# A change to a kernel

A Trainium2 kernel in Tile for eight cores. Each change is traced through the code before it is run; then its result is given, and at the end why.

## The reference

~~~python
import numpy as np
import jax
import jax.numpy as jnp
def _softmax(x, axis=-1):
    return jax.nn.softmax(x, axis=axis)
def _gelu(x):
    return jax.nn.gelu(x, approximate=True)
def _silu(x):
    return jax.nn.silu(x)
def _sigmoid(x):
    return jax.nn.sigmoid(x)
def _layernorm(x, axis=-1, eps=1e-05):
    m = jnp.mean(x, axis=axis, keepdims=True)
    v = jnp.var(x, axis=axis, keepdims=True)
    return (x - m) / jnp.sqrt(v + eps)
def _scatter_add(tgt, idx, src, axis=0):
    return tgt.at[idx].add(src)
def _segment_sum(src, seg, n):
    return jax.ops.segment_sum(src, seg, n)
kernel_name = 'mk_adj_resnorm_d2_adj_r2_9b1f3f'
def setup_float32(seed: int=0):
    np.random.seed(seed)
    _w = jnp.asarray
    def _rec_inputs():
        import jax
        import jax.numpy as jnp
        _gk = jax.random.key(0)
        x = -0.000125 + 0.9999 * jax.random.normal(jax.random.fold_in(_gk, 1), (8, 1024, 256), jnp.float32)
        _a = jax.random.bernoulli(jax.random.fold_in(_gk, 2), 0.0078125, (1024, 1024))
        _af = _a.astype(jnp.float32)
        adj = _af
        return (x, adj)
    x, adj = _rec_inputs()
    def _L0_gnn_setup():
        import jax, jax.numpy as jnp
        import numpy as np
        ALPHA = 0.2
        key = jax.random.key(0)
        k0, k1, k2, k3 = jax.random.split(key, 4)
        B, N, C, F = (64, 512, 256, 256)
        x = jax.random.normal(k0, (B, N, C), dtype=jnp.float32)
        W = jax.random.normal(k1, (C, F), dtype=jnp.float32) * (1.414 / np.sqrt(C + F))
        a = jax.random.normal(k2, (2 * F, 1), dtype=jnp.float32) * (1.414 / np.sqrt(2 * F + 1))
        beta = jnp.ones((1,), dtype=jnp.float32)
        mask = (jax.random.uniform(k3, (N, N)) < 0.3).astype(jnp.float32)
        return {'x': x, 'W': W, 'a': a, 'beta': beta, 'mask': mask}
    _L0_gnn_all = _L0_gnn_setup()
    _L0_gnn_in = {k: v for k, v in _L0_gnn_all.items() if k in ('W', 'a', 'beta')}
    del _L0_gnn_all
    def _L1_gnn_setup():
        import jax, jax.numpy as jnp
        import numpy as np
        B, N, D, T = (64, 128, 256, 3)
        def _lin(v, W, b):
            return jnp.einsum('...i,oi->...o', v, W) + b
        key = jax.random.key(0)
        ks = jax.random.split(key, 12)
        s2 = 1.0 / np.sqrt(2 * D)
        s1 = 1.0 / np.sqrt(D)
        return {'x': jax.random.normal(ks[0], (B, N, D), jnp.float32), 'in_mat': jax.random.uniform(ks[1], (N, N), jnp.float32) / N, 'out_mat': jax.random.uniform(ks[2], (N, N), jnp.float32) / N, 'w3_w': jax.random.normal(ks[3], (D, 2 * D), jnp.float32) * s2, 'w3_b': jnp.zeros((D,), jnp.float32), 'u3_w': jax.random.normal(ks[4], (D, D), jnp.float32) * s1, 'u3_b': jnp.zeros((D,), jnp.float32), 'w4_w': jax.random.normal(ks[5], (D, 2 * D), jnp.float32) * s2, 'w4_b': jnp.zeros((D,), jnp.float32), 'w5_w': jax.random.normal(ks[6], (D, 2 * D), jnp.float32) * s2, 'w5_b': jnp.zeros((D,), jnp.float32), 'u5_w': jax.random.normal(ks[7], (D, D), jnp.float32) * s1, 'u5_b': jnp.zeros((D,), jnp.float32)}
    _L1_gnn_all = _L1_gnn_setup()
    _L1_gnn_in = {k: v for k, v in _L1_gnn_all.items() if k in ('w3_w', 'w3_b', 'u3_w', 'u3_b', 'w4_w', 'w4_b', 'w5_w', 'w5_b', 'u5_w', 'u5_b')}
    del _L1_gnn_all
    return {'x': x, 'adj': adj, 'L0_gnn_W': _L0_gnn_in['W'], 'L0_gnn_a': _L0_gnn_in['a'], 'L0_gnn_beta': _L0_gnn_in['beta'], 'L1_gnn_w3_w': _L1_gnn_in['w3_w'], 'L1_gnn_w3_b': _L1_gnn_in['w3_b'], 'L1_gnn_u3_w': _L1_gnn_in['u3_w'], 'L1_gnn_u3_b': _L1_gnn_in['u3_b'], 'L1_gnn_w4_w': _L1_gnn_in['w4_w'], 'L1_gnn_w4_b': _L1_gnn_in['w4_b'], 'L1_gnn_w5_w': _L1_gnn_in['w5_w'], 'L1_gnn_w5_b': _L1_gnn_in['w5_b'], 'L1_gnn_u5_w': _L1_gnn_in['u5_w'], 'L1_gnn_u5_b': _L1_gnn_in['u5_b']}
def reference_float32(x, adj, L0_gnn_W, L0_gnn_a, L0_gnn_beta, L1_gnn_w3_w, L1_gnn_w3_b, L1_gnn_u3_w, L1_gnn_u3_b, L1_gnn_w4_w, L1_gnn_w4_b, L1_gnn_w5_w, L1_gnn_w5_b, L1_gnn_u5_w, L1_gnn_u5_b):
    import jax
    import jax.numpy as jnp
    def _L0_gnn_ref(x, W, a, beta, mask):
        import jax, jax.numpy as jnp
        import numpy as np
        ALPHA = 0.2
        F_ = W.shape[1]
        h = jnp.einsum('bnc,cf->bnf', x, W)
        a1, a2 = (a[:F_, 0], a[F_:, 0])
        s1 = jnp.einsum('bnf,f->bn', h, a1)
        s2 = jnp.einsum('bnf,f->bn', h, a2)
        e = jax.nn.leaky_relu(s1[:, :, None] + s2[:, None, :], negative_slope=ALPHA)
        e = e * mask[None, :, :]
        att = jax.nn.softmax(e, axis=2)
        h_prime = jnp.einsum('bij,bjf->bif', att, h)
        return jax.nn.elu(h_prime + beta * h)
    def _L1_gnn_ref(x, in_mat, out_mat, w3_w, w3_b, u3_w, u3_b, w4_w, w4_b, w5_w, w5_b, u5_w, u5_b):
        import jax, jax.numpy as jnp
        import numpy as np
        B, N, D, T = (64, 128, 256, 3)
        def _lin(v, W, b):
            return jnp.einsum('...i,oi->...o', v, W) + b
        h = x
        for _ in range(T):
            a_in = jnp.einsum('nm,bmd->bnd', in_mat, h)
            a_out = jnp.einsum('nm,bmd->bnd', out_mat, h)
            av = jnp.concatenate([a_in, a_out], axis=-1)
            z = jax.nn.sigmoid(_lin(av, w3_w, w3_b) + _lin(h, u3_w, u3_b))
            r = jax.nn.sigmoid(_lin(av, w4_w, w4_b) + _lin(h, u3_w, u3_b))
            hv = jnp.tanh(_lin(av, w5_w, w5_b) + _lin(r * h, u5_w, u5_b))
            h = (1.0 - z) * h + z * hv
        return h
    x = _layernorm(x + _L0_gnn_ref(x, L0_gnn_W, L0_gnn_a, L0_gnn_beta, adj), axis=-1)
    x = _layernorm(x + _L1_gnn_ref(x, adj, adj, L1_gnn_w3_w, L1_gnn_w3_b, L1_gnn_u3_w, L1_gnn_u3_b, L1_gnn_w4_w, L1_gnn_w4_b, L1_gnn_w5_w, L1_gnn_w5_b, L1_gnn_u5_w, L1_gnn_u5_b), axis=-1)
    return x
_drawn_inputs = setup_float32
def setup_float32(seed=0):
    import zlib
    import numpy as np
    out = dict(_drawn_inputs(seed))
    spreads = {'L1_gnn_w3_b': (0.0, 0.304),
     'L1_gnn_u3_b': (0.0, 0.285),
     'L1_gnn_w4_b': (0.0, 0.8),
     'L1_gnn_w5_b': (0.0, 0.1),
     'L1_gnn_u5_b': (0.0, 0.1)}
    factors = {'L0_gnn_a': 3.332}
    for name, (base, spread) in spreads.items():
        noise = np.random.default_rng([zlib.crc32(name.encode()), seed]).standard_normal(out[name].shape)
        drawn = base * np.exp(spread * noise) if base else spread * noise
        out[name] = jnp.asarray(drawn.astype(out[name].dtype))
    for name, factor in factors.items():
        out[name] = (out[name] * factor).astype(out[name].dtype)
    return out
def setup_inputs():
    return {k: jnp.asarray(v).astype(jnp.bfloat16) for k, v in setup_float32(0).items()}
def reference(**inputs):
    out = reference_float32(**{k: v.astype(jnp.float32) for k, v in inputs.items()})
    return jax.tree.map(lambda v: v.astype(jnp.bfloat16), out)
~~~

## The kernel

This version passes the check below. Lines that stand in the diff are not repeated here, as marked.

~~~python
from contextlib import ExitStack
import concourse.bass as bass
import concourse.tile as tile
from concourse import mybir
from concourse.kernels.custom_comms.operand import get_peer_info
from concourse.libnrt import ArmIdentity
from concourse.masks import make_identity
F32 = mybir.dt.float32
BF = mybir.dt.bfloat16
HF = mybir.dt.float16
AF = mybir.ActivationFunctionType
OP = mybir.AluOpType
ET = mybir.EngineType
P = 128
N = 1024
D = 256
# ... lines 17 to 23 stand in the diff
    nc = tc.nc
    x = ins["x"][0]
    adj = ins["adj"]
    out = outs[0]
    groups = [list(range(8))]
    with (
        tc.sbuf_pool(name="const", bufs=1) as cst,
        tc.sbuf_pool(name="state", bufs=1) as st,
# ... lines 32 to 71 stand in the diff
        adjT_own = cst.tile([P, T, P], BF, name="adjT_own")
        adjT = cst.tile([P, T, T, P], BF, name="adjT")
        wT = {k: cst.tile([P, 2, D], BF, name="wT_" + k) for k in ("w4", "u3", "d3", "w5", "u5")}
        xT = cst.tile([P, 2, N], BF, name="xT")
        hext = cst.tile([P, T, D], BF, name="hext")
        s1 = cst.tile([P, T], F32, name="s1")
        s1_02 = cst.tile([P, T], F32, name="s1_02")
        s2b08 = cst.tile([P, N], HF, name="s2b08")
        s2b02 = cst.tile([P, N], HF, name="s2b02")
# ... lines 81 to 321 stand in the diff
    def route(a):
        return get_peer_info(a.pa, at[a.logical - a.logical % 8].pa)
    for arm in tc.SwitchCoreId([ET.Pool], n=128):
        rank = arm.logical % 8
        if rank:
            to = route(arm)
            cc.remote_dma(ev[:, rank - 1], og[:], remote_sem=cc.sems[ci], pid=to.peer_pid, routing_id=to.peer_routing_id, dma_engine_mask=to.peer_dma_mask)
        else:
            total = sum(bin(route(at[arm.logical + r]).peer_dma_mask).count("1") for r in range(1, 8))
            cc.wait_entry_barrier(synchronizes=[ev[:]])
            cc.wait_inc(cc.sems[ci], total, acquire=[ev[:]])
def adj_mm(nc, acc, hn, adjT, t, k, c):
    nc.tensor.matmul(acc[k][c][:], hn[:, t, k * P:(k + 1) * P], adjT[:, 4 * c:4 * c + 4, t, :], start=t == 0, stop=t == T - 1)
def evac(nc, aT, acc, c):
    nc.scalar.copy(aT[0][c][:], acc[0][c][:])
    nc.vector.tensor_copy(aT[1][c][:], acc[1][c][:])
def rstd(nc, sm, srcs, ag, nhalf):
    n = len(srcs)
    bn = sm.tile([P, n, 6], F32, tag=f"bn{n}", name="bn")
    for q, src in enumerate(srcs):
        nc.vector.bn_stats(bn[:, q, :], src)
        nc.vector.bn_aggr(ag[:, q, :], bn[:, q, :])
    ve = sm.tile([P, n], F32, tag=f"ve{n}", name="ve")
    nc.gpsimd.tensor_scalar(ve[:], ag[:, :, 1], EPS, None, OP.add)
    rs = sm.tile([P, n], F32, tag=f"rs{n}", name="rs")
    nc.gpsimd.tensor_tensor(rs[:], ve[:], nhalf[:, 0:n], OP.pow)
    return rs
~~~

## The check

Each version is built for the chip and then run in the instruction-level simulator with its race detector on. The run must end, and the outputs must be finite and agree with the reference within bounds. A version can fail by a data race, a semaphore race, a deadlock, NaN or inf, wrong values, a read of memory that it has not written, or a refusal by the build. The simulator fills memory that was never written with NaN and refuses most reads of bytes that still belong to an earlier tile. Tile gives a tile its slot at its first write; tiles of one tag take their slots in the order in which the code first writes them, while other ready work may be reordered; a deadlock over slots is found when the kernel is built. The race detector takes semaphore waits and drains, with what follows from them, as order. Queue order serves between TensorE's matmuls and transposes, except in the row-tile case below; on another engine it does not order a compute instruction's write after an earlier compute instruction's read, whatever the distance. It also counts as data races, when nothing orders them, two engines on one PSUM bank and 32-partition quadrant, reads included; two matmuls from different row tiles of one tiling mode into one bank and quadrant; and two Pool instructions in which different Q7 cores both read or both write the same 16 partitions, the cores being counted from each operand's start partition. A wait on an engine's compute instruction covers its earlier compute instructions. Most reads of SBUF or PSUM bytes last written under another tensor's name are refused, padding included.

## Change 1, to the kernel above

~~~diff
--- before.py
+++ after.py
@@ -17,7 +17,7 @@
 T = 8
 H = 512
 EPS = 1e-5
-LAST_CHUNKS = [(0, 512), (512, 256), (768, 256)]
+LAST_CHUNKS = [(0, 256), (256, 256), (512, 256), (768, 256)]
 def input_shard_spec():
     return {"x": (("core_a", "core_b", "hbm"), None, None)}
 def kernel(tc, ins, outs):
@@ -32,40 +32,52 @@
         tc.sbuf_pool(name="work", bufs=2) as wk,
         tc.sbuf_pool(name="att", bufs=3) as at,
         tc.sbuf_pool(name="small", bufs=6) as sm,
+        tc.psum_pool(name="psb", bufs=2) as psB,
+        tc.psum_pool(name="psa", bufs=1) as psA,
+        tc.manual_schedule(engines={ET.PE, ET.DVE, ET.Activation, ET.Pool, ET.SP}),
+        ExitStack() as stack,
     ):
         x_nat = cst.tile([P, T, D], BF, name="x_nat")
         xr = x.rearrange("(t p) d -> p t d", p=P)
-        wext = cst.tile([P, 2, D + 1], BF, name="wext")
+        w_nat = cst.tile([P, 2, D], BF, name="w_nat")
         arow = cst.tile([P, 512], BF, name="arow")
+        nc.sync.dma_start(out=w_nat[:], in_=ins["L0_gnn_W"].rearrange("(k p) f -> p k f", p=P))
+        nc.sync.dma_start(out=arow[:], in_=ins["L0_gnn_a"].rearrange("f o -> o f").broadcast_to([P, 512]))
         nc.sync.dma_start(out=x_nat[:, 0:4], in_=xr[:, 0:4])
-        nc.scalar.dma_start(out=wext[:, :, 0:D], in_=ins["L0_gnn_W"].rearrange("(k p) f -> p k f", p=P))
-        nc.scalar.dma_start(out=arow[:], in_=ins["L0_gnn_a"].rearrange("f o -> o f").broadcast_to([P, 512]))
         nc.sync.dma_start(out=x_nat[:, 4:8], in_=xr[:, 4:8])
         adj_nat = [cst.tile([P, N], BF, name=f"adj{t}") for t in range(T)]
         nc.sync.dma_start(out=adj_nat[0][:], in_=adj[0:P, :])
+        beta = cst.tile([P, 1], BF, name="beta")
+        nc.sync.dma_start(out=beta[:], in_=ins["L0_gnn_beta"].rearrange("(o f) -> o f", o=1).broadcast_to([P, 1]))
         pid = nc.sync.partition_id()
         adj_own = cst.tile([P, N], BF, name="adj_own")
         nc.sync.dma_start(out=adj_own[:], in_=adj[bass.ds(pid * P, P), :])
-        for t in range(1, T):
-            nc.sync.dma_start(out=adj_nat[t][:], in_=adj[t * P:(t + 1) * P, :])
-        beta = cst.tile([P, 1], BF, name="beta")
-        nc.gpsimd.dma_start(out=beta[:], in_=ins["L0_gnn_beta"].rearrange("(o f) -> o f", o=1).broadcast_to([P, 1]))
-        braw = cst.tile([P, 5, 2], BF, name="braw")
-        for k, nm in enumerate(("L1_gnn_w3_b", "L1_gnn_u3_b", "L1_gnn_w4_b", "L1_gnn_w5_b", "L1_gnn_u5_b")):
-            nc.gpsimd.dma_start(out=braw[:, k, :], in_=ins[nm].rearrange("(o p) -> p o", p=P))
         wraw = {}
         for nm, w in (("L1_gnn_w4_w", 512), ("L1_gnn_u3_w", 256), ("L1_gnn_w5_w", 512), ("L1_gnn_u5_w", 256), ("L1_gnn_w3_w", 512)):
             wraw[nm] = cst.tile([P, 2, w], BF, name="raw_" + nm)
-            nc.sync.dma_start(out=wraw[nm][:], in_=ins[nm].rearrange("(o p) i -> p o i", p=P))
+        def load_adj(*ts):
+            for t in ts:
+                nc.sync.dma_start(out=adj_nat[t][:], in_=adj[t * P:(t + 1) * P, :])
+        def load_w(*nms):
+            for nm in nms:
+                nc.sync.dma_start(out=wraw[nm][:], in_=ins[nm].rearrange("(o p) i -> p o i", p=P))
+        load_adj(1)
+        load_w("L1_gnn_w4_w", "L1_gnn_u3_w")
+        load_adj(2)
+        load_w("L1_gnn_w5_w", "L1_gnn_u5_w", "L1_gnn_w3_w")
+        load_adj(3, 4, 5, 6, 7)
+        braw = cst.tile([P, 5, 2], BF, name="braw")
+        for k, nm in enumerate(("L1_gnn_w3_b", "L1_gnn_u3_b", "L1_gnn_w4_b", "L1_gnn_w5_b", "L1_gnn_u5_b")):
+            nc.sync.dma_start(out=braw[:, k, :], in_=ins[nm].rearrange("(o p) -> p o", p=P))
         ident = cst.tile([P, P], BF, name="ident")
         make_identity(nc, ident[:])
-        nident = cst.tile([P, P], BF, name="nident")
-        nc.vector.tensor_scalar(nident[:], ident[:], -1.0, None, OP.mult)
         warm = cst.tile([P, H], BF, name="warm")
         nc.vector.memset(warm[:], 0.0)
         nhalf = cst.tile([P, 4], F32, name="nhalf")
         nc.vector.memset(nhalf[:], -0.5)
+        nident = cst.tile([P, P], BF, name="nident")
         betaf = cst.tile([P, 1], F32, name="betaf")
+        dgb = cst.tile([P, P], BF, name="dgb")
         bias_r = cst.tile([P, 2], F32, name="bias_r")
         bias_z = cst.tile([P, 2], F32, name="bias_z")
         bias_h = cst.tile([P, 2], F32, name="bias_h")
@@ -81,241 +93,347 @@
         hN = [st.tile([P, T, D], BF, name=f"hN{s}") for s in range(3)]
         hT = [st.tile([P, 2, N], BF, name=f"hT{s}") for s in range(3)]
         every = [st.tile([P, 7, w // P, D], BF, name=f"every{i}") for i, (_, w) in enumerate(LAST_CHUNKS)]
+        wp = psB.tile([P, H], F32, tag="hp", name="wp")
+        for q in range(9):
+            nc.tensor.matmul(wp[:], warm[:, 0:P], warm[:], start=True, stop=True)
+        wa = cst.tile([P, 2, 2], F32, name="wa")
+        wa1 = cst.tile([P, 2], BF, name="wa1")
+        wa2b = cst.tile([P, 2, P], BF, name="wa2b")
+        for a in (1, 0):
+            for k in range(2):
+                scr = wk.tile([P, D], F32, name="scr")
+                nc.vector.tensor_tensor_reduce(scr[:], w_nat[:, k, :], arow[:, a * D:(a + 1) * D], 1.0, 0.0, OP.mult, OP.add, wa[:, k, a:a + 1])
+                if a:
+                    nc.vector.tensor_copy(wa2b[:, k, :], wa[:, k, 1:2].broadcast_to([P, P]))
+        nc.vector.tensor_copy(wa1[:], wa[:, :, 0])
+        for c in range(2):
+            px = psB.tile([P, 2, H], BF, tag="tr", name="px")
+            for k in range(2):
+                for q in range(4):
+                    nc.tensor.transpose(px[:, k, q * P:(q + 1) * P], x_nat[:, 4 * c + q, k * P:(k + 1) * P], ident[:])
+            nc.vector.tensor_copy(xT[:, 0, c * H:(c + 1) * H], px[:, 0, :])
+            nc.scalar.copy(xT[:, 1, c * H:(c + 1) * H], px[:, 1, :])
+        ps1 = psA.tile([P, T], F32, tag="acc11", name="ps1")
+        for c in range(2):
+            cs = slice(c * H, (c + 1) * H)
+            p2 = psB.tile([P, H], F32, tag="hp", name="p2")
+            for k in range(2):
+                nc.tensor.matmul(p2[:], wa2b[:, k, :], xT[:, k, cs], start=k == 0, stop=k == 1)
+            nc.vector.tensor_scalar(s2b08[:, cs], p2[:], 0.8, None, OP.mult)
+            nc.scalar.mul(s2b02[:, cs], p2[:], 0.2)
+            for t in range(4 * c, 4 * c + 4):
+                for k in range(2):
+                    nc.tensor.matmul(ps1[:, t:t + 1], xT[:, k, t * P:(t + 1) * P], wa1[:, k:k + 1], start=k == 0, stop=k == 1)
+        nc.vector.tensor_copy(s1[:], ps1[:])
+        nc.vector.tensor_scalar(s1_02[:], ps1[:], 0.2, None, OP.mult)
+        def x_times_w(i):
+            ph = psA.tile([P, 2, D], F32, tag=f"acc{i % 2}{i // 2 % 2}", name="ph")
+            for q in range(2):
+                for k in range(2):
+                    nc.tensor.matmul(ph[:, q, :], xT[:, k, (2 * i + q) * P:(2 * i + q + 1) * P], w_nat[:, k, :], start=k == 0, stop=k == 1)
+            nc.scalar.copy(hext[:, 2 * i:2 * i + 2, :], ph[:])
+        x_times_w(0)
+        x_times_w(1)
+        pt = psB.tile([P, T, P], BF, tag="tr", name="pt")
+        for mt in range(T):
+            nc.tensor.transpose(pt[:, mt, :], adj_own[:, mt * P:(mt + 1) * P], ident[:])
+        nc.scalar.copy(adjT_own[:], pt[:])
+        agc = ExitStack()
+        cc = agc.enter_context(tc.collective(replica_groups=groups, shared_outs=[adjT[:]], sems=1))
+        (ag_sem,) = cc.sems
+        ag_inc = cc.remote_dma_broadcast_einops(adjT[:], adjT_own[:], remote_sem=ag_sem, repeat="R p t n -> S p R t n")
+        ag_cc = cc
+        x_times_w(2)
+        nc.gpsimd.tensor_copy(betaf[:], beta[:])
+        nc.gpsimd.tensor_scalar(dgb[:], ident[:], betaf[:], None, OP.mult)
+        nc.gpsimd.tensor_scalar(nident[:], ident[:], -1.0, None, OP.mult)
+        spec = {
+            "w4": [("L1_gnn_w4_w", 0, 1), ("L1_gnn_w4_w", 1, 1)],
+            "u3": [("L1_gnn_u3_w", 0, 1)],
+            "w5": [("L1_gnn_w5_w", 0, 1), ("L1_gnn_w5_w", 1, 1)],
+            "u5": [("L1_gnn_u5_w", 0, 1)],
+            "d3": [("L1_gnn_w3_w", 0, 1), ("L1_gnn_w3_w", 1, 1), ("L1_gnn_w4_w", 0, -1), ("L1_gnn_w4_w", 1, -1)],
+        }
+        def weights(key, slot):
+            pw = psA.tile([P, 2, D], F32, tag=slot, name="pw")
+            terms = spec[key]
+            for ik in range(2):
+                for o in range(2):
+                    for q, (nm, half, sg) in enumerate(terms):
+                        nc.tensor.matmul(pw[:, ik, o * P:(o + 1) * P], wraw[nm][:, o, half * D + ik * P:half * D + (ik + 1) * P],
+                                         ident[:] if sg > 0 else nident[:], start=q == 0, stop=q == len(terms) - 1)
+            nc.scalar.copy(wT[key][:], pw[:])
+        es, nmxs, pes, dens, rdgs, peTs, hps, ags, rss, nbs = ({} for _ in range(10))
+        def leaky(t):
+            lk = at.tile([P, N], HF, name="lk")
+            nc.vector.tensor_scalar(lk[:], s2b08[:], s1[:, t:t + 1], s1_02[:, t:t + 1], OP.add, OP.max)
+            nc.vector.tensor_tensor(lk[:], lk[:], s2b02[:], OP.add)
+            es[t] = lk
+        def masked(t):
+            e = at.tile([P, N], F32, name="e", bufs=2)
+            mx = sm.tile([P, 1], F32, name="mx")
+            nc.vector.tensor_tensor_reduce(e[:], es[t][:], adj_nat[t][:], 1.0, -3.0e38, OP.mult, OP.max, mx[:])
+            nmx = sm.tile([P, 1], F32, name="nmx")
+            nc.gpsimd.tensor_scalar(nmx[:], mx[:], -1.0, None, OP.mult)
+            pe = at.tile([P, N], BF, name="pe")
+            den = sm.tile([P, 1], F32, name="den")
+            nc.scalar.activation(pe[:], e[:], AF.Exp, bias=nmx[:], accum_out=den[:])
+            pes[t], dens[t] = pe, den
+        def normaliser(t):
+            rden = sm.tile([P, 1], F32, name="rden")
+            nc.vector.reciprocal(rden[:], dens[t][:])
+            dg = at.tile([P, P], BF, name="dg")
+            nc.vector.tensor_scalar(dg[:], ident[:], rden[:], None, OP.mult)
+            rdgs[t] = dg
+        def turn(t):
+            peT = at.tile([P, T, P], BF, name="peT")
+            for c in range(2):
+                ptr = psB.tile([P, 4, P], F32, tag="tr", name="ptr")
+                for j in range(4):
+                    nc.tensor.matmul(ptr[:, j, :], pes[t][:, (4 * c + j) * P:(4 * c + j + 1) * P], rdgs[t][:], start=True, stop=True)
+                nc.scalar.copy(peT[:, 4 * c:4 * c + 4, :], ptr[:])
+            peTs[t] = peT
+        def attend(t):
+            hp = psB.tile([P, D], F32, tag="hp", name="hp")
+            nc.tensor.matmul(hp[:], dgb[:], hext[:, t, :], start=True, stop=False)
+            for j in range(T):
+                nc.tensor.matmul(hp[:], peTs[t][:, j, :], hext[:, j, :], start=False, stop=j == T - 1)
+            hps[t] = hp
+        def elu_parts(t):
+            m = at.tile([P, D], BF, name="m")
+            nc.scalar.activation(m[:], hps[t][:], AF.Relu, scale=-1.0)
+            ex = at.tile([P, D], BF, name="ex")
+            nc.scalar.activation(ex[:], m[:], AF.Exp, scale=-1.0)
+            rss[t] = (m, ex)
+        def elu_sum(t):
+            hp = hps[t]
+            m, ex = rss[t]
+            for q, src in enumerate((x_nat[:, t, :], m[:], ex[:])):
+                nc.tensor.matmul(hp[:], ident[:], src, start=False, stop=q == 2, skip_group_check=True)
+        def stats(t):
+            ag = sm.tile([P, 1, 2], F32, name="ag")
+            rs = rstd(nc, sm, [hps[t][:]], ag, nhalf)
+            nb = sm.tile([P, 1], F32, name="nb")
+            nc.gpsimd.tensor_scalar(nb[:], ag[:, 0, 0:1], rs[:, 0:1], -1.0, OP.mult, OP.mult)
+            rss[t], nbs[t] = rs, nb
+        def norm(t):
+            nc.scalar.activation(hN[0][:, t, :], hps[t][:], AF.Identity, bias=nbs[t][:], scale=rss[t][:, 0:1])
+        pht = {}
+        def turn_h(t):
+            phT = psB.tile([P, 2, P], BF, tag="tr", name="phT")
+            for k in range(2):
+                nc.tensor.transpose(phT[:, k, :], hN[0][:, t, k * P:(k + 1) * P], ident[:])
+            pht[t] = phT
+        def keep_hT(t):
+            nc.vector.tensor_copy(hT[0][:, :, t * P:(t + 1) * P], pht[t][:])
+        acc = []
+        def first_adj(t):
+            if not acc:
+                acc.extend(new_acc(psA))
+            for k in range(2):
+                for c in range(2):
+                    adj_mm(nc, acc, hN[0], adjT, t, k, c)
+        adj_at = {5: [0], 6: [1], 7: [2], 8: [3], 9: [4, 5], 10: [6, 7]}
+        for t in range(T + 3):
+            if t < T:
+                leaky(t)
+            if 0 <= t - 3:
+                norm(t - 3)
+            if 0 <= t - 2 < T:
+                elu_parts(t - 2)
+            if 0 <= t - 1 < T:
+                normaliser(t - 1)
+                turn(t - 1)
+            if 0 <= t - 3:
+                turn_h(t - 3)
+            if 0 <= t - 2 < T:
+                elu_sum(t - 2)
+            if t < T:
+                masked(t)
+            if t == 0:
+                x_times_w(3)
+                nc.gpsimd.tensor_tensor(bias_z[:], braw[:, 0, :], braw[:, 1, :], OP.add)
+                nc.gpsimd.tensor_tensor(bias_r[:], braw[:, 2, :], braw[:, 1, :], OP.add)
+                nc.gpsimd.tensor_tensor(bias_h[:], braw[:, 3, :], braw[:, 4, :], OP.add)
+            if 0 <= t - 2 < T:
+                stats(t - 2)
+            if 0 <= t - 3:
+                keep_hT(t - 3)
+            if t == 1:
+                weights("w4", "acc00")
+                weights("u3", "acc10")
+            if t == 2:
+                weights("w5", "acc01")
+                weights("u5", "acc11")
+                weights("d3", "acc00")
+            if t == 4:
+                ag_cc.wait_inc(ag_sem, ag_inc, acquire=[adjT[:]])
+                agc.close()
+            for q in adj_at.get(t, ()):
+                first_adj(q)
+            if 0 <= t - 1 < T:
+                attend(t - 1)
+        def new_aT():
+            return [[wk.tile([P, H], BF, tag=f"aT{k}{c}", name=f"aT{k}{c}") for c in range(2)] for k in range(2)]
+        aT = new_aT()
+        for c in range(2):
+            evac(nc, aT, acc, c)
         for ev in every:
             nc.gpsimd.memset(ev[:], 0.0)
-        with tc.psum_pool(name="psb", bufs=2) as psB, tc.psum_pool(name="psa", bufs=1) as psA, tc.manual_schedule(engines={ET.PE}), ExitStack() as stack:
-            wp = psB.tile([P, H], F32, tag="hp", name="wp")
-            for q in range(6):
-                nc.tensor.matmul(wp[:], warm[:, 0:P], warm[:], start=True, stop=True)
-            wa = cst.tile([P, 2, 2], F32, name="wa")
-            wa2b = cst.tile([P, 2, P], BF, name="wa2b")
-            for a in (1, 0):
+        fs = [slice(f * P, (f + 1) * P) for f in range(2)]
+        class Chunk:
+            def __init__(self, s, n0, w, a):
+                self.s, self.n0, self.w, self.a = s, n0, w, a
+                self.ns = slice(n0, n0 + w)
+                self.last = s == 2
+                if self.last:
+                    self.hb = wk.tile([P, 2, w], BF, tag="hb", name="hb")
+                    nc.gpsimd.tensor_tensor(self.hb[:], hT[2][:, :, self.ns], hT[0][:, :, self.ns], OP.add)
+            def tiles(self, nm):
+                w = self.w
+                return [psB.tile([P, w], F32, tag=("tr", "hp")[f], name=f"{nm}{f}")[:] for f in range(2)]
+            def mm(self, dst, key, src, start, stop, f):
                 for k in range(2):
-                    scr = wk.tile([P, D], F32, name="scr")
-                    nc.vector.tensor_tensor_reduce(scr[:], wext[:, k, 0:D], arow[:, a * D:(a + 1) * D], 1.0, 0.0, OP.mult, OP.add, wa[:, k, a:a + 1])
-                    if a:
-                        nc.vector.tensor_copy(wa2b[:, k, :], wa[:, k, 1:2].broadcast_to([P, P]))
-                    else:
-                        nc.vector.tensor_copy(wext[:, k, D:D + 1], wa[:, k, 0:1])
-            for c in range(2):
-                px = psB.tile([P, 2, H], BF, tag="tr", name="px")
+                    nc.tensor.matmul(dst[f], wT[key][:, k, fs[f]], src[k], start=start and k == 0, stop=stop and k == 1, skip_group_check=True)
+            def u3(self):
+                self.pr = self.tiles("pr")
+                self.h = [hT[self.s][:, k, self.ns] for k in range(2)]
+                for f in range(2):
+                    self.mm(self.pr, "u3", self.h, True, False, f)
+            def reset(self):
+                w = self.w
+                self.r, self.z, self.rh, self.hv, self.zh = (wk.tile([P, 2, w], BF, tag=nm, name=nm) for nm in ("r", "z", "rh", "hv", "zh"))
+                for f in range(2):
+                    self.mm(self.pr, "w4", self.a, False, True, f)
+                    nc.scalar.activation(self.r[:, f, :], self.pr[f], AF.Sigmoid, bias=bias_r[:, f:f + 1])
+                    nc.vector.tensor_tensor(self.rh[:, f, :], self.r[:, f, :], self.h[f], OP.mult)
+                self.ph = self.tiles("ph")
+                for f in range(2):
+                    self.mm(self.ph, "w5", self.a, True, False, f)
+            def update(self):
+                for f in range(2):
+                    self.mm(self.pr, "d3", self.a, False, True, f)
+                    nc.scalar.activation(self.z[:, f, :], self.pr[f], AF.Sigmoid, bias=bias_z[:, f:f + 1])
+                hfull = hT[self.s][:, :, self.ns]
+                base = self.hb[:] if self.last else hfull
+                nc.vector.tensor_tensor(self.zh[:], self.z[:], hfull, OP.mult)
+                nc.vector.tensor_tensor(self.zh[:], base, self.zh[:], OP.subtract)
+            def new_h(self):
+                if self.last:
+                    self.hn = wk.tile([P, 2, self.w], BF, tag="hn", name="hn")[:]
+                else:
+                    self.hn = hT[self.s + 1][:, :, self.ns]
+                for f in range(2):
+                    self.mm(self.ph, "u5", [self.rh[:, k, :] for k in range(2)], False, True, f)
+                    nc.scalar.activation(self.hv[:, f, :], self.ph[f], AF.Tanh, bias=bias_h[:, f:f + 1])
+                    nc.vector.tensor_tensor(self.hv[:, f, :], self.z[:, f, :], self.hv[:, f, :], OP.mult)
+                    nc.vector.tensor_tensor(self.hn[:, f, :], self.hv[:, f, :], self.zh[:, f, :], OP.add)
+            def back(self, pool, tag):
+                nt = self.w // P
+                self.pn = pool.tile([P, nt, D], BF, tag=tag, name="pn")
                 for k in range(2):
-                    for q in range(4):
-                        nc.tensor.transpose(px[:, k, q * P:(q + 1) * P], x_nat[:, 4 * c + q, k * P:(k + 1) * P], ident[:])
-                if c == 0:
-                    nc.vector.tensor_copy(xT[:, :, 0:H], px[:])
-                else:
-                    nc.scalar.copy(xT[:, :, H:N], px[:])
-            for c in range(2):
-                cs = slice(c * H, (c + 1) * H)
-                p2 = psB.tile([P, H], F32, tag="hp", name="p2")
-                for k in range(2):
-                    nc.tensor.matmul(p2[:], wa2b[:, k, :], xT[:, k, cs], start=k == 0, stop=k == 1)
-                nc.vector.tensor_scalar(s2b08[:, cs], p2[:], 0.8, None, OP.mult)
-                nc.scalar.mul(s2b02[:, cs], p2[:], 0.2)
-            def x_times_w(t):
-                ph = psA.tile([P, D + 1], F32, tag=f"acc{t % 2}{t // 2 % 2}", name="ph")
-                for k in range(2):
-                    nc.tensor.matmul(ph[:], xT[:, k, t * P:(t + 1) * P], wext[:, k, :], start=k == 0, stop=k == 1)
-                nc.vector.tensor_copy(s1[:, t:t + 1], ph[:, D:D + 1])
-                nc.vector.tensor_scalar(s1_02[:, t:t + 1], ph[:, D:D + 1], 0.2, None, OP.mult)
-                nc.scalar.copy(hext[:, t, :], ph[:, 0:D])
-            for t in range(T):
-                x_times_w(t)
-            def own_adjacency():
-                pt = psB.tile([P, T, P], BF, tag="tr", name="pt")
-                for mt in range(T):
-                    nc.tensor.transpose(pt[:, mt, :], adj_own[:, mt * P:(mt + 1) * P], ident[:])
-                nc.scalar.copy(adjT_own[:], pt[:])
-                with tc.collective(replica_groups=groups, shared_outs=[adjT[:]], sems=1) as cc:
-                    (rs,) = cc.sems
-                    inc = cc.remote_dma_broadcast_einops(adjT[:], adjT_own[:], remote_sem=rs, repeat="R p t n -> S p R t n")
-                    cc.wait_inc(rs, inc, acquire=[adjT[:]])
-            own_adjacency()
-            nc.gpsimd.tensor_copy(betaf[:], beta[:])
-            nc.gpsimd.tensor_tensor(bias_z[:], braw[:, 0, :], braw[:, 1, :], OP.add)
-            nc.gpsimd.tensor_tensor(bias_r[:], braw[:, 2, :], braw[:, 1, :], OP.add)
-            nc.gpsimd.tensor_tensor(bias_h[:], braw[:, 3, :], braw[:, 4, :], OP.add)
-            spec = {
-                "w4": [("L1_gnn_w4_w", 0, 1), ("L1_gnn_w4_w", 1, 1)],
-                "u3": [("L1_gnn_u3_w", 0, 1)],
-                "w5": [("L1_gnn_w5_w", 0, 1), ("L1_gnn_w5_w", 1, 1)],
-                "u5": [("L1_gnn_u5_w", 0, 1)],
-                "d3": [("L1_gnn_w3_w", 0, 1), ("L1_gnn_w3_w", 1, 1), ("L1_gnn_w4_w", 0, -1), ("L1_gnn_w4_w", 1, -1)],
-            }
-            def weights(key, slot):
-                pw = psA.tile([P, 2, D], F32, tag=slot, name="pw")
-                terms = spec[key]
-                for ik in range(2):
-                    for o in range(2):
-                        for q, (nm, half, sg) in enumerate(terms):
-                            nc.tensor.matmul(pw[:, ik, o * P:(o + 1) * P], wraw[nm][:, o, half * D + ik * P:half * D + (ik + 1) * P],
-                                             ident[:] if sg > 0 else nident[:], start=q == 0, stop=q == len(terms) - 1)
-                nc.scalar.copy(wT[key][:], pw[:])
-            pes, peTs, dens, dgs = {}, {}, {}, {}
-            def scores(t):
-                lk = at.tile([P, N], HF, name="lk")
-                nc.vector.tensor_scalar(lk[:], s2b08[:], s1[:, t:t + 1], s1_02[:, t:t + 1], OP.add, OP.max)
-                nc.vector.tensor_tensor(lk[:], lk[:], s2b02[:], OP.add)
-                e = at.tile([P, N], F32, name="e", bufs=2)
-                mx = sm.tile([P, 1], F32, name="mx")
-                nc.vector.tensor_tensor_reduce(e[:], lk[:], adj_nat[t][:], 1.0, -3.0e38, OP.mult, OP.max, mx[:])
-                nmx = sm.tile([P, 1], F32, name="nmx")
-                nc.gpsimd.tensor_scalar(nmx[:], mx[:], -1.0, None, OP.mult)
-                pe = at.tile([P, N], BF, name="pe")
-                den = sm.tile([P, 1], F32, name="den")
-                nc.scalar.activation(pe[:], e[:], AF.Exp, bias=nmx[:], accum_out=den[:])
-                rden = sm.tile([P, 1], F32, name="rden")
-                nc.vector.reciprocal(rden[:], den[:])
-                dg = at.tile([P, P], BF, name="dg")
-                nc.vector.tensor_scalar(dg[:], ident[:], den[:], betaf[:], OP.mult, OP.mult)
-                pes[t], dens[t], dgs[t] = pe, rden, dg
-            def turn(t):
-                ptr = psB.tile([P, T, P], BF, tag="tr", name="ptr")
-                for j in range(T):
-                    nc.tensor.transpose(ptr[:, j, :], pes[t][:, j * P:(j + 1) * P], ident[:])
-                peT = at.tile([P, T, P], BF, name="peT")
-                nc.scalar.copy(peT[:], ptr[:])
-                peTs[t] = peT
-            def attend(t):
-                hp = psB.tile([P, D], F32, tag="hp", name="hp")
-                nc.tensor.matmul(hp[:], dgs[t][:], hext[:, t, :], start=True, stop=False)
-                for j in range(T):
-                    nc.tensor.matmul(hp[:], peTs[t][:, j, :], hext[:, j, :], start=False, stop=j == T - 1)
-                ex = at.tile([P, D], F32, name="ex")
-                nc.scalar.activation(ex[:], hp[:], AF.Exp, scale=dens[t][:])
-                rx = at.tile([P, D], F32, name="rx")
-                nc.scalar.activation(rx[:], hp[:], AF.Relu, scale=dens[t][:])
-                y = at.tile([P, D], F32, name="y")
-                nc.vector.scalar_tensor_tensor(y[:], ex[:], 1.0, rx[:], OP.min, OP.add)
-                nc.gpsimd.tensor_tensor(y[:], y[:], x_nat[:, t, :], OP.add)
-                ag = sm.tile([P, 1, 2], F32, name="ag")
-                rs = rstd(nc, sm, [y[:]], ag, nhalf)
-                nb = sm.tile([P, 1], F32, name="nb")
-                nc.vector.scalar_tensor_tensor(nb[:], ag[:, 0, 0:1], -1.0, rs[:, 0:1], OP.mult, OP.mult)
-                nc.scalar.activation(hN[0][:, t, :], y[:], AF.Identity, bias=nb[:], scale=rs[:, 0:1])
-            acc = []
-            def first_adj(t):
-                if not acc:
-                    acc.extend([[psA.tile([P, H], F32, tag=f"acc{k}{c}", name=f"acc{k}{c}") for c in range(2)] for k in range(2)])
-                phT = psB.tile([P, 2, P], BF, tag="tr", name="phT")
-                for k in range(2):
-                    nc.tensor.transpose(phT[:, k, :], hN[0][:, t, k * P:(k + 1) * P], ident[:])
-                nc.vector.tensor_copy(hT[0][:, :, t * P:(t + 1) * P], phT[:])
+                    for q in range(nt):
+                        nc.tensor.transpose(self.pn[:, q, k * P:(k + 1) * P], self.hn[:, k, q * P:(q + 1) * P], ident[:])
+                if not self.last:
+                    nc.vector.tensor_copy(hN[self.s + 1][:, self.n0 // P:self.n0 // P + nt, :], self.pn[:])
+            def finish(self, i):
+                nt = self.w // P
+                og = wk.tile([P, nt, D], BF, tag="og", name="og")
+                ag = sm.tile([P, nt, 2], F32, tag="agl", name="agl")
+                rs = rstd(nc, sm, [self.pn[:, q, :] for q in range(nt)], ag, nhalf)
+                self.fin = (i, og, ag, rs)
+            def send(self):
+                i, og, ag, rs = self.fin
+                for q in range(self.w // P):
+                    nc.vector.tensor_scalar(og[:, q, :], self.pn[:, q, :], ag[:, q, 0:1], rs[:, q:q + 1], OP.subtract, OP.mult)
+                gather(tc, nc, cc, i, og, every[i])
+                rows = out[:, self.ns, :].rearrange("b (t p) d -> p b t d", p=P)
+                nc.sync.dma_start(out=rows[:, 0], in_=og[:])
+                for q in range(self.w // P):
+                    nc.sync.dma_start(out=rows[:, 1:8, q], in_=every[i][:, :, q])
+        for s in range(2):
+            c0, c1 = (Chunk(s, c * H, H, [aT[k][c][:] for k in range(2)]) for c in range(2))
+            c0.u3()
+            c0.reset()
+            c0.update()
+            c0.new_h()
+            c1.u3()
+            c1.reset()
+            c1.update()
+            c0.back(psA, "acc10")
+            c1.new_h()
+            if s == 0:
+                acc = new_acc(psA)
+                for t in range(3):
+                    for k in range(2):
+                        for c in range(2):
+                            adj_mm(nc, acc, hN[1], adjT, t, k, c)
+                c1.back(psB, "tr")
                 for k in range(2):
                     for c in range(2):
-                        adj_mm(nc, acc, hN[0], adjT, t, k, c)
-            for t in range(T + 3):
-                if t < T:
-                    scores(t)
-                    turn(t)
-                if t == 1:
-                    for q, key in enumerate(("w4", "u3", "w5", "u5")):
-                        weights(key, f"acc{q % 2}{q // 2}")
-                if t == 2:
-                    weights("d3", "acc00")
-                if 1 <= t <= T:
-                    attend(t - 1)
-                if t >= 3:
-                    first_adj(t - 3)
-            aT = [[wk.tile([P, H], BF, tag=f"aT{k}{c}", name=f"aT{k}{c}") for c in range(2)] for k in range(2)]
-            for c in range(2):
-                evac(nc, aT, acc, c)
-            for s in range(3):
-                last = s == 2
-                cc = None
-                if last:
-                    cc = stack.enter_context(tc.collective(replica_groups=groups, shared_outs=[e[:] for e in every], sems=len(LAST_CHUNKS)))
-                chunks = LAST_CHUNKS if last else [(0, H), (H, H)]
-                pend = []
-                for ci, (n0, w) in enumerate(chunks):
-                    gates(tc, nc, psB, wk, sm, s, ci, n0, w, wT, hT, aT, bias_r, bias_z, bias_h, last, pend,
-                          lambda i, hn: turn_back(tc, nc, psA, wk, sm, s, i, chunks[i], hn, hN, ident, nhalf, last, every, out, cc))
-                if not last:
-                    acc = [[psA.tile([P, H], F32, tag=f"acc{k}{c}", name=f"acc{k}{c}") for c in range(2)] for k in range(2)]
-                    for t in range(4):
+                        adj_mm(nc, acc, hN[1], adjT, 3, k, c)
+                aT = new_aT()
+                for c in range(2):
+                    for t in range(4, 8):
                         for k in range(2):
-                            for c in range(2):
-                                adj_mm(nc, acc, hN[s + 1], adjT, t, k, c)
-                    while pend:
-                        pend.pop(0)(psB, "tr")
-                    aT = [[wk.tile([P, H], BF, tag=f"aT{k}{c}", name=f"aT{k}{c}") for c in range(2)] for k in range(2)]
-                    for c in range(2):
-                        for t in range(4, 8):
-                            for k in range(2):
-                                adj_mm(nc, acc, hN[s + 1], adjT, t, k, c)
-                        evac(nc, aT, acc, c)
-                else:
-                    while pend:
-                        pend.pop(0)(psB, "tr")
-def gates(tc, nc, psB, wk, sm, s, ci, n0, w, wT, hT, aT, bias_r, bias_z, bias_h, last, pend, finish):
-    ns = slice(n0, n0 + w)
-    c, q0 = n0 // H, n0 % H
-    qs = slice(q0, q0 + w)
-    h = hT[s]
-    r = wk.tile([P, 2, w], BF, tag="r", name="r")
-    z = wk.tile([P, 2, w], BF, tag="z", name="z")
-    rh = wk.tile([P, 2, w], BF, tag="rh", name="rh")
-    hv = wk.tile([P, 2, w], BF, tag="hv", name="hv")
-    zh = wk.tile([P, 2, w], BF, tag="zh", name="zh")
-    if last:
-        hb = wk.tile([P, 2, w], BF, tag="hb", name="hb")
-        nc.gpsimd.tensor_tensor(hb[:], h[:, :, ns], hT[0][:, :, ns], OP.add)
-        hn = wk.tile([P, 2, w], BF, tag="hn", name="hn")
-        hn_ap, base = hn, hb
-    else:
-        hn_ap, base = hT[s + 1][:, :, ns], h[:, :, ns]
-    pr = [psB.tile([P, w], F32, tag=("tr", "hp")[f], name=f"pr{f}") for f in range(2)]
-    fs = [slice(f * P, (f + 1) * P) for f in range(2)]
-    for f in range(2):
-        for k in range(2):
-            nc.tensor.matmul(pr[f][:], wT["u3"][:, k, fs[f]], h[:, k, ns], start=k == 0, stop=False)
-    for f in range(2):
-        for k in range(2):
-            nc.tensor.matmul(pr[f][:], wT["w4"][:, k, fs[f]], aT[k][c][:, qs], start=False, stop=k == 1)
-        nc.scalar.activation(r[:, f, :], pr[f][:], AF.Sigmoid, bias=bias_r[:, f:f + 1])
-        nc.vector.tensor_tensor(rh[:, f, :], r[:, f, :], h[:, f, ns], OP.mult)
-    ph = [psB.tile([P, w], F32, tag=("tr", "hp")[f], name=f"ph{f}") for f in range(2)]
-    for f in range(2):
-        for k in range(2):
-            nc.tensor.matmul(ph[f][:], wT["w5"][:, k, fs[f]], aT[k][c][:, qs], start=k == 0, stop=False)
-    for f in range(2):
-        for k in range(2):
-            nc.tensor.matmul(pr[f][:], wT["d3"][:, k, fs[f]], aT[k][c][:, qs], start=False, stop=k == 1, skip_group_check=True)
-        nc.scalar.activation(z[:, f, :], pr[f][:], AF.Sigmoid, bias=bias_z[:, f:f + 1])
-        nc.vector.tensor_tensor(zh[:, f, :], z[:, f, :], h[:, f, ns], OP.mult)
-        nc.vector.tensor_tensor(zh[:, f, :], base[:, f, :], zh[:, f, :], OP.subtract)
-    while pend:
-        pend.pop(0)(None, None)
-    for f in range(2):
-        for k in range(2):
-            nc.tensor.matmul(ph[f][:], wT["u5"][:, k, fs[f]], rh[:, k, :], start=False, stop=k == 1)
-        nc.scalar.activation(hv[:, f, :], ph[f][:], AF.Tanh, bias=bias_h[:, f:f + 1])
-        nc.vector.tensor_tensor(hv[:, f, :], z[:, f, :], hv[:, f, :], OP.mult)
-        nc.vector.tensor_tensor(hn_ap[:, f, :], hv[:, f, :], zh[:, f, :], OP.add)
-    pend.append(lambda pool, tag: finish(ci, hn_ap)(pool, tag))
-def turn_back(tc, nc, psA, wk, sm, s, ci, chunk, hn, hN, ident, nhalf, last, every, out, cc):
-    n0, w = chunk
-    nt = w // P
-    def run(pool, tag):
-        pool, tag = (psA, f"acc1{ci % 2}") if pool is None else (pool, tag)
-        pn = pool.tile([P, nt, D], BF, tag=tag, name="pn")
-        for k in range(2):
-            for q in range(nt):
-                nc.tensor.transpose(pn[:, q, k * P:(k + 1) * P], hn[:, k, q * P:(q + 1) * P], ident[:])
-        if not last:
-            nc.vector.tensor_copy(hN[s + 1][:, n0 // P:n0 // P + nt, :], pn[:])
-            return
-        og = wk.tile([P, nt, D], BF, tag="og", name="og")
-        ag = sm.tile([P, nt, 2], F32, tag="agl", name="agl")
-        rs = rstd(nc, sm, [pn[:, q, :] for q in range(nt)], ag, nhalf)
-        for q in range(nt):
-            nc.vector.tensor_scalar(og[:, q, :], pn[:, q, :], ag[:, q, 0:1], rs[:, q:q + 1], OP.subtract, OP.mult)
-        gather(tc, nc, cc, ci, og, every[ci])
-        for b in range(8):
-            (nc.sync if b % 2 else nc.scalar).dma_start(
-                out=out[b, n0:n0 + w, :].rearrange("(t p) d -> p t d", p=P), in_=og[:] if b == 0 else every[ci][:, b - 1])
-    return run
+                            adj_mm(nc, acc, hN[1], adjT, t, k, c)
+                    evac(nc, aT, acc, c)
+        cc = stack.enter_context(tc.collective(replica_groups=groups, shared_outs=[e[:] for e in every], sems=len(LAST_CHUNKS)))
+        slots = ["acc00", "acc10", "acc01", "acc11"]
+        la, aa, ch = {}, {}, {}
+        def last_adj(j, ts):
+            n0, w = LAST_CHUNKS[j]
+            if j not in la:
+                la[j] = psA.tile([P, 2, w], F32, tag=slots[j % 4], name="la")
+            for k in range(2):
+                for t in ts:
+                    nc.tensor.matmul(la[j][:, k, :], hN[2][:, t, k * P:(k + 1) * P], adjT[:, n0 // P:(n0 + w) // P, t, :],
+                                     start=t == 0 and k == 0, stop=t == T - 1, skip_group_check=True)
+            if T - 1 in ts:
+                a = wk.tile([P, 2, w], BF, tag="la", name="lasb")
+                nc.scalar.copy(a[:, 0, :], la[j][:, 0, :])
+                nc.vector.tensor_copy(a[:, 1, :], la[j][:, 1, :])
+                ch[j] = Chunk(2, n0, w, [a[:, k, :] for k in range(2)])
+        lo, hi = range(4), range(4, 8)
+        last_adj(0, lo)
+        last_adj(1, lo)
+        c1.back(psB, "tr")
+        last_adj(2, lo)
+        last_adj(3, lo)
+        last_adj(0, hi)
+        last_adj(1, hi)
+        ch[0].u3()
+        ch[0].reset()
+        ch[0].update()
+        last_adj(2, hi)
+        ch[0].new_h()
+        ch[1].u3()
+        ch[1].reset()
+        ch[1].update()
+        ch[0].back(psA, slots[0])
+        ch[0].finish(0)
+        last_adj(3, hi)
+        ch[0].send()
+        ch[1].new_h()
+        ch[2].u3()
+        ch[2].reset()
+        ch[2].update()
+        ch[1].back(psA, slots[1])
+        ch[1].finish(1)
+        ch[3].u3()
+        ch[2].new_h()
+        ch[1].send()
+        ch[3].reset()
+        ch[3].update()
+        ch[2].back(psA, slots[2])
+        ch[2].finish(2)
+        ch[3].new_h()
+        ch[2].send()
+        ch[3].back(psA, slots[3])
+        ch[3].finish(3)
+        ch[3].send()
+def new_acc(psA):
+    return [[psA.tile([P, H], F32, tag=f"acc{k}{c}", name=f"acc{k}{c}") for c in range(2)] for k in range(2)]
 def gather(tc, nc, cc, ci, og, ev):
     arms = [ArmIdentity(k, n=128) for k in range(128)]
     at = {a.logical: a for a in arms}
~~~

### Trace

1. Hunks in order.
   - `LAST_CHUNKS` becomes four chunks of 256, so `every` has four tiles and there are four semaphores.
   - The PSUM pools move to the outer `with`, and `manual_schedule` covers PE, DVE, Activation, Pool and SP.
   - Loads move to SP. `w_nat` replaces `wext`, and `nident` and `dgb` are made on Pool.
   - The first collective stays open from the adjacency broadcast until t == 4.
   - Attention is rewritten: 1/den goes into `dg`, and the ELU is summed in PSUM.
   - The gates become class `Chunk`. The last step uses `last_adj` with tags `la` and slots acc00 to acc11. Output stores go through `rows`.

2. PSUM space. Tags `hp` and `tr` with 2 buffers make 4 banks, and acc00, acc10, acc01, acc11 make 4 more, 8 in all. Among the largest tiles are `px` (2·512·2 = 2048 B), `ptr` (4·128·4 = 2048 B), `pw` and `ph` (2·256·4 = 2048 B) and `la` (2·256·4 = 2048 B). Each fills exactly one bank.

3. First writes of the new names. `w_nat` is loaded whole. `wa[:, k, a:a+1]` is written for all four (k, a) before `wa1` reads `wa[:, :, 0]`. `dgb` reads `ident` and `betaf`, and `betaf` is written on the line before. `nident` is written before `weights("d3")` at t = 2. `braw` is fully loaded by five DMAs before the bias adds at t == 0. None is read unwritten.

4. Groups sharing a bank. `ps1` gets eight columns, each `start=k == 0, stop=k == 1`, finished before the next starts. The Trainium skill's PSUM page says `first_mm` clears bits, not data, so finished columns survive. `ph`, `pw` and `ptr` follow the same sequence. `last_adj` interleaves two groups: `start=t == 0 and k == 0`. For k = 0, t = 0 clears the bank; k = 1, t = 0 then finds its columns clear and overwrites; the hi half accumulates. The two halves use disjoint columns, so the values are right.

5. Does `elu_sum` add onto a closed group safely? `attend(t-1)` ends with `stop=j == T - 1`, which the PSUM page says changes no bits. At the next trip `elu_parts` reads `hps[t]`, and then three matmuls with `start=False` add x, m and ex. The bits remain set because the other live `hp` tile is in another bank. The write after the ScalarE read is a tracked dependency on the same tile, and the third operand `ex` comes from `m`, which comes from that read.

6. Algebra. v + relu(−v) = relu(v), and exp(−m) = exp(min(v, 0)). The missing −1 is a constant over the row, which the layernorm removes. `turn` gives ptr[j, i] = pe[i, j]·rden[i], and `attend` gives beta·h plus att·h. `rden` rounded to bf16 costs under half a percent of a row scale. `stats` and `norm` give (hp − mean)·rs. The reference is matched to rounding.

7. `hp` slots. wp, p2, p2, hp0, hp1, hp2 and on share two slots. At t = 3, `attend(2)` takes the slot of hp0. Its readers are `elu_parts(0)` and `stats(0)` at t = 2 and `norm(0)` at the head of t = 3, all earlier in code order. At t = 8, `attend(7)` takes hp5's slot and `norm(5)` is at the head of t = 8. Every needed release precedes the write.

8. `tr` slots in a middle trip, t = 5: `ptr` twice for tile 4, then `phT` for tile 2. The third write needs the first `ptr` copied by ScalarE, which is earlier in order. The second `ptr` at t = 6 needs `keep_hT(2)`, on DVE at t = 5. Apart from DVE's earlier work in code order, that waits only on the transposes. No cycle forms.

9. Deadlock among ordered queues. DVE at t runs leaky(t), normaliser(t−1), masked(t), stats(t−2), keep_hT(t−3). Activation runs norm(t−3), elu_parts(t−2), the two turn copies, the exp of t. Pool runs nmx(t), then the rstd work. Each input is produced earlier in code order, so ordered queues can always advance. At t = 10, `norm(7)` precedes `first_adj(7)`. At t = 9, tiles 4 and 5 were normalised at t = 7 and 8.

10. The open collective. `ag_cc` and `ag_sem` hold the first collective and `cc` is rebound later. `ag_cc.wait_inc(... acquire=[adjT[:]])` at t = 4 precedes the first reader of `adjT`, `first_adj(0)` at t = 5. The remote source `adjT_own` is written once. The second collective opens after `agc.close()`, and `send` reads `cc` at call time, hence the second. The internals of the collective are not printed, so nothing rests on them.

11. acc slots. ps1 (acc11) is read before `x_times_w(3)` at t = 0; acc01 passes from `x_times_w(2)` to w5; acc00 passes from w4 to d3 to the accumulators at t = 5. In the recurrent loop `c0.back(psA, "acc10")` follows the evacuation of the old acc10, and its DVE copy precedes the new accumulators or `la[1]`.

12. Gate slots. Chunks alternate pr and ph in each tag. `ch[3].u3()` runs before `ch[2].new_h()` and needs ch2's pr, last read in `ch[2].update()`, which is earlier. `ch[3].reset()` needs ch2's ph, read in `ch[2].new_h()`, also earlier. `c1.back(psB, "tr")` after s = 1 takes c1's pr slot, already free.

13. SBUF rings with two buffers. Does the third `hb` or `la` tile wait on something later? ch2's are written in `last_adj(2, hi)`, after `ch[0].update()`, the last reader of ch0's `hb` and `a`. ch3's come in `last_adj(3, hi)`, after `ch[1].update()`. `og` of ch2 reuses ch0's after its DMAs, which Tile waits for. `hn` of ch2 follows `ch[0].back`. All in order.

14. Two engines on one bank: `px[:, 0]` goes to DVE and `px[:, 1]` to ScalarE, and the halves of `la[j]` go to ScalarE and DVE. The Trainium skill's PSUM page makes simultaneous reads of one bank and quadrant a collision. Both halves belong to one tensor, and Tile serialises same-bank pairs of two engines within a tensor, so an order exists.

15. Last gather. `every[i]` is [P, 7, 2, 256], zeroed on Pool before the second collective opens. `ev[:, rank - 1]` is [P, 2, 256] like `og`. `rows[:, 1:8, q]` and `every[i][:, :, q]` are both [P, 7, 256]. Rank 0 waits on `cc.sems[ci]` with its own semaphore for each of four chunks. Other ranks only send, so Pool's blocking on rank 0 closes no cross-core cycle. The stores follow `acquire=[ev[:]]`.

16. Operands. Pool instructions read only SBUF (`ag`, `rs`, `mx`, `braw`, `ident` and others), all from partition 0. PSUM transposes keep bf16 output. Moved DMAs on SP neither cast nor accumulate. `every` stays 28 KiB in total and the F32 `rx` and `y` are gone, so space shrinks there.

17. Weighing. No step leaves an open fault. The riskiest new access is the reopened accumulation in `elu_sum`. It is closed by `start=False` on a bank that holds only that tile, with `ex` ordering the last addition behind the ScalarE read. Residual doubt lies in the core switch under manual Pool scheduling. The forecast is a pass.

Verdict before the run: it passes the check (chance of passing: 82 in 100).

### Result

The version passed the check.

## Why change 1 passed

A near version gave wrong values:

~~~text
AssertionError: relative error 2.999540e-01 > 2e-2
assert 0.2999540130466461 < 0.02
~~~

From that version to this one:

~~~diff
--- before.py
+++ after.py
@@ -292,7 +292,4 @@
             def tiles(self, nm):
                 w = self.w
-                if self.last:
-                    t = psB.tile([P, 2, w], F32, tag="tr" if nm == "pr" else "hp", name=nm)
-                    return [t[:, f, :] for f in range(2)]
                 return [psB.tile([P, w], F32, tag=("tr", "hp")[f], name=f"{nm}{f}")[:] for f in range(2)]
             def mm(self, dst, key, src, start, stop, f):
@@ -392,5 +389,5 @@
                 for t in ts:
                     nc.tensor.matmul(la[j][:, k, :], hN[2][:, t, k * P:(k + 1) * P], adjT[:, n0 // P:(n0 + w) // P, t, :],
-                                     start=t == 0, stop=t == T - 1, skip_group_check=True)
+                                     start=t == 0 and k == 0, stop=t == T - 1, skip_group_check=True)
             if T - 1 in ts:
                 a = wk.tile([P, 2, w], BF, tag="la", name="lasb")
~~~

The easiest place to break is two accumulation groups open at once in one PSUM bank. `last_adj` keeps `la[j]` as [P, 2, 256] F32, 2048 bytes, exactly one bank, and runs k = 0 over `lo`, then k = 1 over `lo`, then both over `hi`. The PSUM page gives the rule: a matmul with `first_mm` clears the written-bits of the whole bank in the quadrants it writes, and one without it overwrites where the bit is clear.

With `start=t == 0 and k == 0` only the first matmul clears. Column half k = 1 then finds clear bits and overwrites, and both `hi` runs add.

The near version used `start=t == 0`. There k = 1, t = 0 clears half 0's bits, so k = 0, t = 4 overwrites the sum of t = 0 to 3.

Its `tiles` also put both f halves in one bank for the last step. The f = 1 start in `u3` clears the bits of f = 0, not its data, so `w4` at f = 0 overwrites the `u3` term there; likewise `u5` at f = 0 overwrites the `w5` term in `ph`. The passing `tiles` gives each f its own tile, hence its own bank.

Both differences lose terms and leave finite values, which fits 2.999540e-01 against 2e-2. The message does not say how much of the error is due to each, and no run with only one of them is shown.

On a chip. No chip run of this version is shown, and a pass in the simulator leaves that open.

The trace in hindsight. Step 4 decided it: it ran `start=t == 0 and k == 0` through `lo` and `hi` by the bit rule. It did not trace the gates' `mm` starts across f, the near version's other fault; step 12 covers only when slots are released.

Step 15 is false at "Pool's blocking on rank 0" if the wait on `cc.sems[ci]` is meant: by default `cc.wait_inc` executes nothing and holds no engine, inside arms too. That core's later reads and writes of `ev` wait, so the stores are held by `acquire=[ev[:]]`, as the step also says.

The doubt left in step 17 about the core switch under manual Pool scheduling is settled for the simulator by the pass. Step 10 named the collective's internals as not printed and rested nothing on them.

To carry over. When accumulation groups are split or interleaved within one PSUM bank, list every start in issue order and check that no later start in that bank and quadrant comes before another group's remaining additions; otherwise drop the later start, if the groups use disjoint columns and the first start clears the bank for both, or give each group its own bank.
